# A change to a kernel

A Trainium2 kernel in Tile for eight cores. Each change is traced through the code before it is run; then its result is given, and at the end why.

## The inputs

From the reference program:

~~~python
kernel_name = 'mk_macaron_d2_jaxref_r8_62f761'
~~~

The reference program's inputs, by name, type and shape, before any split over the cores:

~~~text
L0_attn_x: bfloat16 [4, 512, 128]
L0_attn_qkv_w: bfloat16 [3072, 128]
L0_attn_out_w: bfloat16 [128, 1024]
L0_attn_bias_p: bfloat16 [16, 1, 1]
L0_attn_bias_a: bfloat16 [16, 1, 1]
L0_attn_rope_freqs: bfloat16 [32]
L0_ffn_gate_w: bfloat16 [32, 128]
L0_ffn_gate_b: bfloat16 [32]
L0_ffn_w1: bfloat16 [32, 129, 512]
L0_ffn_w2: bfloat16 [32, 513, 128]
L1_attn_Wq: bfloat16 [128, 128]
L1_attn_Wk: bfloat16 [128, 128]
L1_attn_Wv: bfloat16 [128, 128]
L1_attn_Wo: bfloat16 [128, 128]
L1_ffn_w_gate: bfloat16 [352, 128]
L1_ffn_w_up: bfloat16 [352, 128]
L1_ffn_w_down: bfloat16 [128, 352]
~~~

## The kernel

This version passes the check below. Parts that the changes do not touch are left out, as marked.

~~~python
import numpy as np
import concourse.bass as bass
from concourse.replica_groups import get_hbm_peer
from concourse import mybir
BF = mybir.dt.bfloat16
F32 = mybir.dt.float32
FR = mybir.dt.float32r
F16 = mybir.dt.float16
I32 = mybir.dt.int32
A = mybir.AluOpType
AF = mybir.ActivationFunctionType
AX = mybir.AxisListType
G = [list(range(8))]
EPS = 1e-5
MAGIC = 1.5 * 2.0**22
RTIE = 1.0 + 2.0**-21
def input_shard_spec():
    e8 = ("core_a", "core_b", "hbm")
    return {
        "L0_attn_x": (("core_a", "core_b"), None, None),
        "L0_attn_out_w": (None, "hbm"),
        "L0_attn_bias_p": ("hbm", None, None),
# ... lines 23 to 33 left out
def _consts():
# ... lines 35 to 61 left out
    p[1] = np.arange(512)
    return c, q.reshape(2, 2, 512), p
def kernel(tc, ins, outs):
    nc = tc.nc
    out = outs[0]
    V, S, T, P = nc.vector, nc.scalar, nc.tensor, nc.gpsimd
# ... lines 68 to 75 left out
    with contextlib.ExitStack() as es:
        cp = es.enter_context(tc.sbuf_pool(name="const", bufs=1))
        wp = es.enter_context(tc.sbuf_pool(name="work", bufs=1))
        ps_sc = es.enter_context(tc.psum_pool(name="ps_sc", bufs=2))
        ps_acc = es.enter_context(tc.psum_pool(name="ps_acc", bufs=1))
        ps_mm = es.enter_context(tc.psum_pool(name="ps_mm", bufs=1))
        def ct(shape, dt, name):
            return cp.tile(shape, dt, name=name)
        mmc = [0]
        def mm_tile(name="mm", dt=F32, slot=None):
            if slot is None:
                slot = mmc[0] % 2
                mmc[0] += 1
            return ps_mm.tile([128, 512 if dt == F32 else 1024], dt, name=name, tag="mm%d" % slot)
        def act_tables(set_id, ap):
            S.add_instruction(
                mybir.InstLoadActFuncSet(
                    act_func_set_id=set_id, name=nc.get_next_instruction_name(),
                    ins=[S.lower_ap(ap)], outs=[S.lower_ap(ap)],
                )
            )
        ET = mybir.EngineType
        es.enter_context(tc.manual_schedule(engines={ET.PE, ET.Activation, ET.DVE, ET.Pool}))
        fillers = []
        def F(n=1):
            for _ in range(n):
                if fillers:
                    fillers.pop(0)()
        pos = ct([128, 512], F32, "pos")
        P.iota(pos[:], [[1, 512]], base=0, channel_multiplier=0, allow_small_or_imprecise_dtypes=True)
        dist = wp.tile([128, 896], F32, name="dist", tag="ee", bufs=3)
# ... lines 107 to 110 left out
        S.dma_start(out=cst[:], in_=cst_d.ap())
# ... lines 112 to 133 left out
        pa = ct([128, 2, 8], BF, "pa")
        for j, nm_ in enumerate(("L0_attn_bias_p", "L0_attn_bias_a")):
            src = ins[nm_][:, 0, 0]
            S.dma_start(out=pa[:, j, :], in_=bass.AP(tensor=src.tensor, offset=src.offset, ap=[[0, 128], [1, 8]]))
# ... lines 138 to 184 left out
        Lt = wp.tile([128, 8, 896], F32, name="Lt", tag="lt")
        Et = wp.tile([128, 8, 512], F32, name="Et", tag="every")
        VH = ct([128, 4, 8, 128], FR, "VH")
        wT = ct([128, 3, 512], BF, "wT")
        wR = ct([128, 2, 512], BF, "wR")
        owT = ct([128, 4, 128], F32, "owT")
        ang = wp.tile([128, 512], F32, name="ang", tag="ta", bufs=2)
        nn = wp.tile([128, 512], F32, name="nn", tag="tb", bufs=2)
        RB = 1.5 * 2.0**23
        C1 = 6.28125
        C2 = float(2 * np.pi - C1)
        PI = 3.1415925
# ... lines 197 to 208 left out
        def R(n):
            for _ in range(n):
                if ropes:
                    ropes.pop(0)()
        def sines():
            act_tables(9, hg6[:])
            S.activation(cosT[:], nn[:], AF.Sin)
            S.activation(sinT[:], ang[:], AF.Sin)
            P.tensor_scalar(sinT[:], sinT[:], cst[:, 256:257], None, A.mult)
            act_tables(10, hg6[:])
        def bias_tables(h0, h1):
            for h in range(h0, h1):
                S.activation(Lt[:, h, :], dist[:], AF.Ln, scale=pac[:, 1, h : h + 1], bias=1.0)
        def bias_factors():
            for h in range(8):
                S.activation(Et[:, h, :], Lt[:, h, 256:768], AF.Exp, scale=pac[:, 2, h : h + 1])
        def w_transposes(j):
            ps = ps_sc.tile([128, 2048], BF, name="wtp", tag="sc")
            for t in range(4):
                T.transpose(ps[:, t * 128 : t * 128 + 128], wqkv[:, j, t, :] if j < 3 else owb[:, t, :], identb[:])
            if j == 3:
                V.tensor_copy(owT[:].rearrange("p t d -> p (t d)"), ps[:, 0:512])
                return
            V.tensor_copy(wT[:, j, :], ps[:, 0:512])
            if j < 2:
                src = wT[:, j, :].rearrange("p (h two f) -> p h two f", two=2, f=32)
                dst = wR[:, j, :].rearrange("p (h two f) -> p h two f", two=2, f=32)
                P.tensor_copy(dst[:, :, 0, :], src[:, :, 1, :])
# ... lines 237 to 242 left out
        def gram(j):
            gp = ps_sc.tile([128, 2, 512], F32, name="gram", tag="sc")[:, 0, :]
            for t in range(4):
                w_ = wT[:, j, t * 128 : t * 128 + 128]
                T.matmul(gp[:, t * 128 : t * 128 + 128], w_, w_, start=True, stop=True)
            gj = wp.tile([128, 512], F32, name="gj", tag="pt", bufs=4)
            S.activation(gj[:], gp, AF.Square, accum_out=gs[:, j : j + 1])
        def gram_flag():
            gp = ps_sc.tile([128, 2, 512], F32, name="gram", tag="sc")[:, 0, :]
            T.matmul(gp[:, 0:2], onesf[:], gs[:], start=True, stop=True)
            V.tensor_copy(g2[:], gp[:, 0:2])
            V.tensor_scalar(uns[:], g2[:, 0:1], g2[:, 1:2], float(30.0**4 / 2.0**16), A.mult, A.is_ge)
            V.tensor_copy(unsi[:], uns[:])
            V.tensor_scalar(safe8[:], uns[:], -0.125, 0.125, A.mult, A.add)
        def bias_params():
            V.tensor_scalar(pac[:, 0:2, :], pa[:], 0.01, None, A.max)
            V.tensor_scalar(pac[:, 2, :], pac[:, 0, :], -1.0, None, A.mult)
            V.tensor_scalar(pac[:, 0, :], pac[:, 0, :], -8.0, None, A.mult)
        x32 = ct([128, 4, 128], F32, "x32")
        V.tensor_copy(x32[:], xb[:])
        def layernorm(x, nt, xn):
            st = wp.tile([128, nt, 6], F32, name="lnst", tag="lnst")
            mv = wp.tile([128, nt, 2], F32, name="lnmv", tag="lnmv")
            for t in range(nt):
                V.bn_stats(st[:, t, :], x[:, t, :])
            for t in range(nt):
                V.bn_aggr(mv[:, t, :], st[:, t, :])
            rs = wp.tile([128, nt], F32, name="lnrs", tag="lnrs")
            S.activation(rs[:], mv[:, :, 1], AF.Ln, bias=epsc[:, 0:1])
            S.activation(rs[:], rs[:], AF.Exp, scale=-0.5)
            for t in range(nt):
                V.tensor_scalar(xn[:, t, :], x[:, t, :], mv[:, t, 0:1], rs[:, t : t + 1], A.subtract, A.mult)
        def transpose_split(xn, nt, xh, xl):
            ps = mm_tile("xT")
            for t in range(nt):
                T.transpose(ps[:, t * 128 : t * 128 + 128], xn[:, t, :], ident)
            S.copy(xh, ps[:, 0 : nt * 128])
            V.tensor_tensor(xl, ps[:, 0 : nt * 128], xh, A.subtract)
        def transpose_hi(xn, nt, xh):
            ps = mm_tile("xT", slot=1)
            for t in range(nt):
                T.transpose(ps[:, t * 128 : t * 128 + 128], xn[:, t, :], ident)
            S.copy(xh, ps[:, 0 : nt * 128])
            return ps
        def warm_up(n):
            wu = ps_acc.tile([128, 2, 512], F32, name="warm", tag="acc")
            for i in range(n):
                T.matmul(wu[:, i % 2, :], wT[:, 0, 0:128], wT[:, i % 3, :], start=True, stop=True)
        def quant(x, nb, np_, dst, floor, tag, xn=None, c=None, n0=0):
            am = wp.tile([np_, nb], F32, name="qam", tag=tag + "am")
            V.tensor_reduce(am[:], x, AX.X, A.max, apply_absolute_value=True)
            yield
            sc = wp.tile([np_, nb], F32, name="qsc", tag=tag + "sc")
            V.tensor_scalar(sc[:], am[:], 1.0 / 6.0, floor, A.mult, A.max)
            yield
            rs = wp.tile([np_, nb], F32, name="qrs", tag=tag + "rs")
            V.tensor_scalar(rs[:], sc[:], RTIE, None, A.mult)
            yield
            V.reciprocal(rs[:], rs[:])
            yield
            V.tensor_tensor(xn, x, rs[:].unsqueeze(2).to_broadcast([np_, nb, 16]), A.mult)
            yield
            V.tensor_scalar(c.bitcast(I32), xn.bitcast(I32), 0x7F800000, None, A.bitwise_and)
            yield
            V.tensor_scalar(c, c, 1.0, MAGIC, A.max, A.mult)
            yield
            V.tensor_tensor(xn, xn, c, A.add)
            yield
            V.tensor_tensor(xn, xn, c, A.subtract)
            yield
            V.tensor_tensor(dst, xn, sc[:].unsqueeze(2).to_broadcast([np_, nb, 16]), A.mult)
            yield
        bg = [iter(())]
        def B(n):
            for _ in range(n):
                next(bg[0], None)
        gwT = ct([128, 64], BF, "gwT")
        def prep_gate():
            ps = mm_tile("gwps", BF)
            T.transpose(ps[:, 0:32], gwb[:], identb[0:32, 0:32])
            V.tensor_copy(gwT[:].rearrange("p (l e) -> p l e", l=2), ps[:, 0:32].unsqueeze(1).to_broadcast([128, 2, 32]))
        def moe(xn, xh, xl, idx):
            lg = mm_tile("lg")
            T.matmul(lg[0:64, :], gwT[:], xh, start=True, stop=False)
            T.matmul(lg[0:64, :], gwT[:], xl, start=False, stop=True)
            F()
            v8 = wp.tile([64, 8], F32, name="v8", tag="v8")
            V.max(v8[:], lg[0:64, :])
            nm = wp.tile([64, 1], F32, name="nm", tag="nm")
            V.tensor_scalar(nm[:], v8[:, 0:1], -1.0, None, A.mult)
            ex = wp.tile([64, 2, 512], F32, name="ex", tag="av")[:, 0, :]
            sm = wp.tile([64, 1], F32, name="sm", tag="sm")
            S.activation(ex, lg[0:64, :], AF.Exp, bias=nm[:, 0:1], accum_out=sm[:])
            mk = wp.tile([64, 512], F32, name="mk", tag="mk")
            V.tensor_scalar(mk[:], lg[0:64, :], v8[:, 7:8], None, A.is_ge)
            F()
            rs = wp.tile([64, 1], F32, name="mrs", tag="mrs")
            V.reciprocal(rs[:], sm[:])
            M = wp.tile([64, 512], F32, name="M", tag="M")
            V.scalar_tensor_tensor(M[:], ex, rs[:, 0:1], mk[:], A.mult, A.mult)
            mt = mm_tile("mt")
            for t in range(4):
                T.transpose(mt[:, t * 32 : t * 32 + 32], M[0:32, t * 128 : t * 128 + 128], ident[0:32, 0:32])
            MT = wp.tile([128, 4, 32], F32, name="MT", tag="MT")
            V.tensor_copy(MT[:].rearrange("p t e -> p (t e)"), mt[:, 0:128])
            F()
            mg = mm_tile("mg")
            for t in range(4):
                T.matmul(mg[:, 0:32], xn[:, t, :], MT[:, t, :], start=(t == 0), stop=(t == 3))
            F()
            ms = wp.tile([128, 8, 4], F32, name="ms", tag="ms")
            V.tensor_copy(ms[:].rearrange("p a b -> p (a b)"), mg[:, 0:32])
            mr = wp.tile([128, 8, 4], F32, name="mr", tag="mr")
            with tc.collective(replica_groups=G, shared_outs=[mr[:]], sems=1, alternate_barrier_sems=True) as cc:
                inc = cc.remote_dma_broadcast_einops(mr[:], ms[:], remote_sem=cc.sems[0], rearrange="R P S F -> S P R F")
                F(2)
                hp = mm_tile("hp")
                for ec in range(16):
                    T.matmul(
                        hp[:, ec * 16 : ec * 16 + 16], b1sb[:, ec // 4, (ec % 4) * 128 : (ec % 4) * 128 + 128], onesz[:],
                        start=(ec == 0), stop=False, skip_group_check=True,
                    )
                cc.wait_inc(cc.sems[0], inc, acquire=[mr[:]])
            mhl = wp.tile([128, 4, 2, 8], F16, name="mhl", tag="mhl")
# ... lines 367 to 369 left out
            for ec in range(16):
                e, c = ec // 4, ec % 4
                T.matmul(
                    hp[:, ec * 16 : ec * 16 + 16], w1sb[:, e, c * 128 : c * 128 + 128],
                    mhl[:, e].rearrange("p a b -> p (a b)"), start=False, stop=(ec == 15), skip_group_check=True,
                )
            B(4)
            hs = wp.tile([128, 16, 8], F32, name="hs", tag="hs")
            V.tensor_reduce(hs[:], hp[:, 0:256].rearrange("p (a l r) -> p a r l", l=2, r=8), AX.X, A.add)
            hg = wp.tile([128, 16, 8], F32, name="hg", tag="hg")
# ... lines 380 to 382 left out
            hh = wp.tile([128, 16, 2, 8], F16, name="hh", tag="hh")
            V.tensor_copy(hh[:, :, 0, :], hg[:])
            V.tensor_tensor(hh[:, :, 1, :], hg[:], hh[:, :, 0, :], A.subtract)
            op = mm_tile("op")
            T.matmul(op[0:16, :], onesz[:], b2sb[:].rearrange("o e d -> o (e d)"), start=True, stop=False, skip_group_check=True)
            for e in range(4):
                for c in range(4):
                    T.matmul(
                        op[0:16, e * 128 : e * 128 + 128], hh[:, e * 4 + c].rearrange("p l r -> p (l r)"), w2sb[:, e, c, :],
                        start=False, stop=(e == 3 and c == 3), skip_group_check=True,
                    )
            osb = wp.tile([16, 512], F32, name="osb", tag="mk")
            V.tensor_copy(osb[:], op[0:16, :])
            oall = wp.tile([64, 128], F32, name="oall", tag="oall")
            with tc.collective(replica_groups=G, shared_outs=[oall[:]], sems=1, alternate_barrier_sems=True) as cc:
# ... lines 398 to 404 left out
                cc.wait_inc(cc.sems[0], inc, acquire=[oall[:]])
            return M, oall
        wall = ct([128, 8, 152], F32, "wall")
        wsrc = ct([128, 152], F32, "wsrc")
        def blocks(ap):
            return ap.rearrange("p (b s) -> p b s", s=16)
        def prep_weights():
            wa = wp.tile([128, 2, 512], F32, name="wa", tag="pt", bufs=4)
# ... lines 413 to 418 left out
            ps = ps_sc.tile([128, 2, 512], F32, name="wgp", tag="sc")[:, 0, :]
# ... lines 420 to 423 left out
            yield
            S.copy(wsrc[:, 0:88], ps[:, 0:88])
            for s_, n, c in ((0, 96, 88), (1, 80, 120)):
                S.copy(
                    wsrc[0:n, c : c + 32].rearrange("p (h o) -> p h o", h=2),
                    ps[0:n, c : c + 32].rearrange("p (o h) -> p h o", h=2),
# ... lines 430 to 445 left out
        def attn1_weights():
            P.tensor_copy(maskb[:], cst[:, 128:256])
            P.tensor_copy(grp8[:], cst[:, 260:388])
            P.memset(wqp[:], 0.0)
            for j in range(2):
                for g in range(2):
                    for l in range(3):
                        P.tensor_copy(
                            wqp[:, j, g, :].rearrange("p (i f) -> p i f", f=32)[:, :, 8 * l : 8 * l + 8],
                            wq1[:, j, g * 32 : g * 32 + 32].rearrange("p (i f) -> p i f", f=8),
                        )
            P.tensor_copy(wo1[:], wo1b[:])
        def value_ones():
            for t in range(4):
                P.tensor_copy(VH[:, t, :, 64:128], onesf[:, 0:64].unsqueeze(1).to_broadcast([128, 8, 64]))
# ... lines 461 to 473 left out
            inc = cc.remote_dma_broadcast_einops(wall[:], wsrc[:], remote_sem=cc.sems[0], repeat="R p f -> S p R f")
            cc.wait_inc(cc.sems[0], inc, acquire=[wall[:]])
        attn1_weights()
        yp = mm_tile("yp")
        for t in range(4):
            T.matmul(yp[:, t * 128 : t * 128 + 128], M[:, t * 128 : t * 128 + 128], oall[:], start=True, stop=True)
        xf = x32[:].rearrange("p t d -> p (t d)")
        V.scalar_tensor_tensor(xf, yp[:], 0.5, xf, A.mult, A.add)
        layernorm(x32, 4, xn)
        warm_up(10)
        xps = transpose_hi(xn, 4, xh[:])
        VL = wp.tile([128, 4, 8, 64], FR, name="VL", tag="vl8")
        def project_v(t, vp):
            T.matmul(vp, xh[:, t * 128 : t * 128 + 128], wT[:, 2, :], start=True, stop=False)
            T.matmul(vp, xl[:, t * 128 : t * 128 + 128], wT[:, 2, :], start=False, stop=True)
            vv = vp.rearrange("p (h f) -> p h f", f=64)
            S.copy(VH[:, t, :, 0:64], vv)
            return lambda: V.tensor_tensor(VL[:, t], vv, VH[:, t, :, 0:64].bitcast(F32), A.subtract)
        oT = wp.tile([128, 4, 512], F32, name="oT", tag="big8")
        halves = {}
        def project_mm(pr, j, a, slot=0):
            p_ = mm_tile("qa", slot=slot)
            T.matmul(p_[:], (wT, wR)[a][:, j, pr * 128 : pr * 128 + 128], xh[:], start=True, stop=True)
            return p_
        def project_rot(p_, j, a):
            t_ = wp.tile([128, 512], F32, name="ta", tag=("ta", "tb")[a], bufs=2)
            V.tensor_tensor(t_[:], p_[:], (cosT, sinT)[a][:], A.mult)
            if a == 0:
                halves[0] = t_
                return None
            qr = wp.tile([128, 512], FR, name="qr%d" % j, tag="qr%d" % j, bufs=2)
            P.tensor_tensor(qr[:], halves[0][:], t_[:], A.add)
            return qr
        def project(pr, j):
            project_rot(project_mm(pr, j, 0), j, 0)
            return project_rot(project_mm(pr, j, 1), j, 1)
        def attn0(true_max):
            yps = []
# ... lines 512 to 514 left out
            def row_max(pr):
                q_, k_ = rots[pr]
                if True:
                    mrow = wp.tile([1, 2, 512], F32, name="mrow", tag="rc")
                    mcol = wp.tile([128, 2, 4], F32, name="mcol", tag="mcol")
                    for i in range(2):
                        for t in range(4):
                            sc = ps_sc.tile([128, 2, 512], F32, name="scm", tag="sc")
# ... lines 523 to 526 left out
                            zz = wp.tile([128, 2, 512], F32, name="zm", tag="ee", bufs=3)
# ... lines 528 to 531 left out
                            V.tensor_reduce(mcol[:, i, t : t + 1], zz[:, 0, :], AX.X, A.max, negate=True)
                            mp = mm_tile("mp", slot=0)
                            T.transpose(mp[0:1, 0:128], mcol[:, i, t : t + 1], ident)
                            V.tensor_copy(mrow[:, i, t * 128 : t * 128 + 128], mp[0:1, 0:128])
                mrows[pr] = mrow
            def scores(pr, kt):
                if kt == 0 and true_max:
                    row_max(pr)
                q_, k_ = rots[pr]
                sc = ps_sc.tile([128, 2, 512], F32, name="sc", tag="sc")
                for i in range(2):
                    T.matmul(
                        sc[:, i, :], k_[64 * i : 64 * i + 64, kt * 128 : kt * 128 + 128], q_[64 * i : 64 * i + 64, :],
                        start=True, stop=not true_max, tile_position=(64 * i, 0), skip_group_check=true_max,
                    )
                    if true_max:
                        T.matmul(sc[:, i, :], onesf[0:1, :], mrows[pr][:, i, :], start=False, stop=True, skip_group_check=True)
                scs[pr, kt] = sc
            def probs(pr, kt):
                sc = scs[pr, kt]
                zz = wp.tile([128, 2, 512], F32, name="zz", tag="ee", bufs=3)
                pt = wp.tile([128, 2, 512], FR, name="pt", tag="pt", bufs=4)
                if kt == 1 and not true_max:
                    S.activation(zz[:], sc[:], AF.Exp, scale=safe8[:, 0:1])
                    P.tensor_tensor(pt[:], zz[:], Et[:, 2 * pr : 2 * pr + 2, :], A.mult)
                else:
                    for i in range(2):
                        h = 2 * pr + i
                        V.scalar_tensor_tensor(
                            zz[:, i, :], Lt[:, h, 384 - 128 * kt : 896 - 128 * kt], pac[:, 0, h : h + 1], sc[:, i, :], A.mult, A.add
                        )
                    S.activation(pt[:], zz[:], AF.Exp, scale=0.125 if true_max else safe8[:, 0:1])
                return pt
            def values(pr, kt, pt, acc, first, last):
                for i in range(2):
                    h = 2 * pr + i
                    T.matmul(acc[:, i, :], VH[:, kt, h, :], pt[:, i, :], start=first, stop=False, skip_group_check=True)
                    T.matmul(acc[0:64, i, :], VL[:, kt, h, :], pt[:, i, :], start=False, stop=last, skip_group_check=True)
            rcs = {}
            def normalize(pr, acc):
                rc = wp.tile([64, 2, 512], F32, name="rc", tag="rc")
                for i in range(2):
                    S.activation(rc[:, i, :], acc[64:128, i, :], AF.Ln)
                    S.activation(rc[:, i, :], rc[:, i, :], AF.Exp, scale=-1.0)
                    V.tensor_tensor(oT[64 * i : 64 * i + 64, pr, :], acc[0:64, i, :], rc[:, i, :], A.mult)
            def evacuate(pr, acc):
                av = wp.tile([128, 2, 512], F32, name="av", tag="av")
                S.copy(av[:], acc[:])
                rcs[pr] = av
            def normalize_sb(pr):
                av = rcs[pr]
                rc = wp.tile([64, 2, 512], F32, name="rc", tag="rc")
                S.activation(rc[:], av[64:128], AF.Ln)
                S.activation(rc[:], rc[:], AF.Exp, scale=-1.0)
                for i in range(2):
                    P.tensor_tensor(oT[64 * i : 64 * i + 64, pr, :], av[0:64, i, :], rc[:, i, :], A.mult)
            def out_proj(pr):
                if not yps:
                    yps.append(mm_tile("yo", slot=1))
                yp = yps[0]
                for t in range(4):
                    T.matmul(
                        yp[:, t * 128 : t * 128 + 128], oT[:, pr, t * 128 : t * 128 + 128], owT[:, pr, :],
                        start=(pr == 0 and t == 0), stop=(pr == 3), skip_group_check=True,
                    )
            if true_max:
                rots[0] = [project(0, j) for j in range(2)]
            else:
                V.tensor_tensor(xl[:], xps[:, 0:512], xh[:], A.subtract)
                rots[0] = []
                first = []
                for j in range(2):
                    p_ = ps_sc.tile([128, 2, 512], F32, name="qa0", tag="sc")
                    for a in range(2):
                        T.matmul(p_[:, a, :], (wT, wR)[a][:, j, 0:128], xh[:], start=True, stop=True)
                    first.append(p_)
                late = {}
                for t, slot in ((0, 0), (2, 1)):
                    late[t] = project_v(t, mm_tile("vp", slot=slot)[:])
                for j in range(2):
                    t_ = [wp.tile([128, 512], F32, name="ta", tag=("ta", "tb")[a], bufs=2) for a in range(2)]
                    for a in range(2):
                        V.tensor_tensor(t_[a][:], first[j][:, a, :], (cosT, sinT)[a][:], A.mult)
                    qr = wp.tile([128, 512], FR, name="qr%d" % j, tag="qr%d" % j, bufs=2)
                    (P if j == 0 else V).tensor_tensor(qr[:], t_[0][:], t_[1][:], A.add)
                    rots[0].append(qr)
            if true_max:
                units = [(pr, kt) for pr in range(4) for kt in range(4)]
                for pr in range(4):
                    acc = ps_acc.tile([128, 2, 512], F32, name="acc", tag="acc")
                    for kt in range(4):
                        scores(pr, kt)
                        values(pr, kt, probs(pr, kt), acc, kt == 0, kt == 3)
                    normalize(pr, acc)
                    out_proj(pr)
                    if pr < 3:
                        rots[pr + 1] = [project(pr + 1, j) for j in range(2)]
            else:
                units = [(pr, kt) for pr in range(4) for kt in (1, 0, 2, 3)]
                parts = [(pr, j, a) for pr in range(1, 4) for j in range(2) for a in range(2)]
                pmm = {}
                def part_mm(k):
                    if k < 12:
                        pmm[k] = project_mm(*parts[k])
                def part_rot(k):
                    if k < 12:
                        pr_, j_, a_ = parts[k]
                        q_ = project_rot(pmm[k], j_, a_)
                        if a_ == 1:
                            rots.setdefault(pr_, []).append(q_)
                scores(*units[0])
                scores(*units[1])
                late[0]()
                part_mm(0)
                vps = ps_acc.tile([128, 2, 512], F32, name="vps", tag="acc")
                pts = {}
                accs = {}
                for u in range(18):
                    if u == 0:
                        pts[0] = probs(*units[0])
                        for i, t in enumerate((1, 3)):
                            late[t] = project_v(t, vps[:, i, :])
                        k = 1
                        part_rot(0)
                        part_mm(1)
                    elif u < 16:
                        if u % 4 == 0:
                            part_rot(u + 3)
                            pts[u] = probs(*units[u])
                        else:
                            pts[u] = probs(*units[u])
                            for k in {1: (1, 2), 2: (3, 4)}.get(u, (u + 2, ) if u == 3 else (u + 3,)):
                                if u == 1 or u == 2:
                                    part_rot(k)
                                    if k % 2:
                                        part_mm(k + 1)
                                elif u == 3:
                                    part_rot(k)
                                    part_mm(6)
                                    part_rot(6)
                                else:
                                    part_rot(k)
                        if u == 1:
                            late[2]()
                            late[1]()
                        if u == 2:
                            late[3]()
                    if u % 4 == 2 and u > 4:
                        normalize_sb(u // 4 - 1)
                    w = u - 2
                    for w in (u - 2,) if u < 17 else (15,):
                        if w % 4 > 0 and w > 0:
                            pw = w // 4
                            if w % 4 == 1:
                                accs[pw] = ps_acc.tile([128, 2, 512], F32, name="acc", tag="acc")
                            values(pw, units[w][1], pts[w], accs[pw], w % 4 == 1, w % 4 == 3)
                            if w % 4 == 2:
                                values(pw, 1, pts[4 * pw], accs[pw], False, False)
                            if w % 4 == 3 and pw < 3:
                                evacuate(pw, accs[pw])
                    if u + 2 < 16:
                        scores(*units[u + 2])
                    if u > 0:
                        part_mm({1: 3, 2: 5, 3: 7}.get(u, u + 4))
                    if u % 4 == 0 and u >= 8:
                        out_proj(u // 4 - 2)
                normalize(3, accs[3])
                out_proj(3)
            V.tensor_copy(ysb[:], yps[0][:])
        ysb = wp.tile([128, 512], F32, name="ysb", tag="ysb")
        attn0(False)
        flag = nc.values_load(unsi[0:1, 0:1], min_val=0, max_val=1)
        with tc.If(flag > 0):
            attn0(True)
        def pair_exchange(dst, src, during=None):
            with tc.collective(replica_groups=G, shared_outs=[dst], sems=1, alternate_barrier_sems=True) as cc:
                for arm in tc.SwitchCoreId([ET.Pool], n=128):
                    peer = get_hbm_peer(arm.pa)
                    cc.remote_dma(
                        dst, src, remote_sem=cc.sems[0], pid=peer.peer_pid, routing_id=peer.peer_routing_id,
                        dma_engine_mask=peer.peer_dma_mask,
                    )
                if during:
                    during()
                cc.wait_inc(cc.sems[0], 16, acquire=[dst])
        ypart = wp.tile([128, 512], F32, name="ypart", tag="every")
        pair_exchange(ypart[:], ysb[:], lambda: V.tensor_tensor(xf, xf, ysb[:], A.add))
        V.tensor_tensor(xf, xf, ypart[:], A.add)
        l1b = wp.tile([128, 7168], FR, name="l1b", tag="lt")
        V1 = l1b[:, 0:4096].rearrange("p (t h f) -> p t h f", t=4, f=128)
        grp = l1b[:, 4096:4608].rearrange("p (i f) -> p i f", f=128)
        def attn1_pads():
            zr = wp.tile([128, 512], F32, name="zr", tag="ee", bufs=3)
            P.memset(zr[:], 0.0)
            for i in range(8):
                P.tensor_copy(l1b[:, 512 * i : 512 * i + 512], zr[:])
            b_ = V1[:, 0, 0, 64:80]
            for t in range(4):
                d_ = bass.AP(
                    tensor=b_.tensor, offset=b_.offset + 1024 * t, ap=[list(b_.ap[0]), [512, 2], [144, 4], [1, 16]]
                )
                P.tensor_copy(d_, onesf[:].rearrange("p (g i f) -> p g i f", g=2, f=16))
# ... lines 734 to 739 left out
        V.tensor_copy(Mo[:], M[:, bass.ds(half * 256, 256)])
        yp = mm_tile("yp2")
        for t in range(2):
            T.matmul(yp[:, t * 128 : t * 128 + 128], Mo[:, t * 128 : t * 128 + 128], oall[:], start=True, stop=True)
# ... lines 744 to 747 left out
        def ffn_tile(t, yp):
            st = wp.tile([128, 6], F32, name="lnst", tag="lnst%d" % t)
            mv = wp.tile([128, 2], F32, name="lnmv", tag="lnmv%d" % t)
            rs = wp.tile([128, 1], F32, name="lnrs", tag="lnrs%d" % t)
            V.bn_stats(st[:], xo[:, t, :])
            yield
            V.bn_aggr(mv[:], st[:])
            S.activation(rs[:], mv[:, 1:2], AF.Ln, bias=epsc[:, 0:1])
            S.activation(rs[:], rs[:], AF.Exp, scale=-0.5)
            yield
            V.tensor_scalar(xno[:, t, :], xo[:, t, :], mv[:, 0:1], rs[:], A.subtract, A.mult)
            yield
            xw = wp.tile([128, 3, 128], F32, name="xw", tag="xw%d" % t)
            yield from quant(
                blocks(xno[:, t, :]), 8, 128, blocks(xw[:, 2, :]), 1e-12, "x%d" % t, blocks(xw[:, 0, :]), blocks(xw[:, 1, :])
            )
            xp = mm_tile("xqT", slot=t)
            T.transpose(xp[:, 0:128], xw[:, 2, :], ident)
            xqT = wp.tile([128, 128], F32, name="xqTs", tag="xqTs%d" % t)
            S.copy(xqT[:], xp[:, 0:128])
            yield
            gu = ps_sc.tile([128, 2, 512], F32, name="gu", tag="sc")
# ... lines 770 to 772 left out
            th = wp.tile([128, 512], F32, name="th", tag="ta", bufs=2)
            S.activation(th[:, 0:352], gu[:, 0, 0:352], AF.Tanh, scale=0.5)
            yield
            a_ = wp.tile([128, 2, 512], F32, name="ffa", tag="pt", bufs=4)
            b_ = wp.tile([128, 2, 512], F32, name="ffb", tag="pt", bufs=4)
# ... lines 778 to 782 left out
            yield from quant(blocks(h), 22, 128, blocks(hq), 2e-12, "h%d" % t, blocks(hn), blocks(hc))
            hp = mm_tile("hqT", slot=t)
            parts = [(h_, s_, 96 - 16 * s_, 176 * h_ + 96 * s_) for h_ in range(2) for s_ in range(2)]
            for c, (h_, s_, n, i0) in enumerate(parts):
                T.transpose(hp[0:n, c * 128 : c * 128 + 128], hq[:, i0 : i0 + n], ident)
            hqT = wp.tile([128, 512], F32, name="hqTs", tag="tb", bufs=2)
            for s_, n in ((0, 96), (1, 80)):
                S.copy(
                    hqT[0:n, :].rearrange("p (h s q) -> p h s q", h=2, s=2)[:, :, s_],
                    hp[0:n, :].rearrange("p (h s q) -> p h s q", h=2, s=2)[:, :, s_],
                )
            yield
            for c, (h_, s_, n, i0) in enumerate(parts):
                o0 = 88 + 32 * s_ + 16 * h_
                T.matmul(
                    yp[:, t * 128 : t * 128 + 128], hqT[0:n, c * 128 : c * 128 + 128], wall[0:n, :, o0 : o0 + 16],
                    start=(c == 0 and t == 0), stop=(c == 3), skip_group_check=True,
                )
            yield
            V.scalar_tensor_tensor(xo[:, t, :], yp[:, t * 128 : t * 128 + 128], 0.25, xo[:, t, :], A.mult, A.add)
            yield
        def ffn():
            yp = ps_acc.tile([128, 2, 512], F32, name="ffy", tag="acc")[:, 0, :]
            tiles = [ffn_tile(t, yp) for t in range(2)]
            live = 2
            while live:
                live = 0
                for g_ in tiles:
                    live += next(g_, 0) is None
        ffn()
        act_tables(6, hg6[:])
# ... lines 814 to 816 left out
        xpart = wp.tile([128, 2, 256], F16, name="xpart", tag="every")
        def own_tokens():
            V.tensor_copy(xh[:, bass.ds(half * 256, 256)], xhl[:, 0, :])
            P.tensor_copy(xl[:, bass.ds(half * 256, 256)], xhl[:, 1, :])
        pair_exchange(xpart[:].rearrange("p l f -> p (l f)"), xhl[:].rearrange("p l f -> p (l f)"), own_tokens)
        V.tensor_copy(xh[:, bass.ds((1 - half) * 256, 256)], xpart[:, 0, :])
        S.copy(xl[:, bass.ds((1 - half) * 256, 256)], xpart[:, 1, :])
        yT = wp.tile([128, 2, 512], F32, name="yT", tag="vl8")
        qk1 = wp.tile([128, 2, 2, 512], FR, name="qk1", tag="big8")
# ... lines 826 to 832 left out
        for g in range(2):
            pq = ps_sc.tile([128, 2, 512], F32, name="pq", tag="sc")
            for j in range(2):
                T.matmul(pq[:, j, :], wqp[:, j, g, :], xh[:], start=True, stop=False)
                T.matmul(pq[:, j, :], wqp[:, j, g, :], xl[:], start=False, stop=False)
                T.matmul(pq[:, j, :], augw[:, j, g, :], augp[:], start=False, stop=True)
            pqs.append(pq)
        def v1_slots(g, l):
            b_ = V1[:, 0, 4 * g, 8 * l : 8 * l + 8]
            return bass.AP(tensor=b_.tensor, offset=b_.offset, ap=[list(b_.ap[0]), [1024, 4], [144, 4], [1, 8]])
        def split(g):
            hq_ = wp.tile([128, 2, 512], FR, name="hq_", tag="pt", bufs=4)
            S.copy(hq_[:], pqs[g][:])
            sq = wp.tile([128, 2, 512], FR, name="sq", tag="pt", bufs=4)
            S.activation(sq[:], hq_[:].bitcast(F32), AF.Square)
            for j in range(2):
                V.scalar_tensor_tensor(
                    qk1[:, g, j, :], hq_[:, j, :].bitcast(F32), cst[:, 257 + j : 258 + j], pqs[g][:, j, :], A.mult, A.add
                )
            return sq
        def norm_max(g, sq, nr, j0, j1):
            for j in range(j0, j1):
                T.matmul(nr[:, j - j0, :], grp8[:], sq[:, j, :], start=True, stop=True)
            V.tensor_reduce(nmx[:, g, j0:j1], nr[:, 0 : j1 - j0, :], AX.X, A.max)
        def unsafe_a(g):
            V.tensor_tensor(un1[:, g : g + 1], nmx[:, g, 0:1], nmx[:, g, 1:2], A.mult)
            V.tensor_scalar(un1[:, g : g + 1], un1[:, g : g + 1], 8.0 * 60.0**2, None, A.is_ge)
        def unsafe_b(g):
            fp_ = mm_tile("fp", slot=0)
            T.matmul(fp_[:, 0:1], onesf[:], un1[:, g : g + 1], start=True, stop=True)
            V.tensor_scalar(safe1[:, g : g + 1], fp_[:, 0:1], 0.5, IR8, A.is_lt, A.mult)
            V.tensor_copy(un2[:, g : g + 1], fp_[:, 0:1])
        sq0 = split(0)
        nr0 = ps_acc.tile([128, 2, 512], F32, name="nr", tag="acc")
        norm_max(0, sq0, nr0, 0, 2)
        unsafe_a(0)
        vp = mm_tile("v1p", slot=1)
        for t in range(4):
            T.matmul(vp[:, t * 64 : t * 64 + 64], xh[:, t * 128 : t * 128 + 128], wv1[:], start=True, stop=False)
            T.matmul(vp[:, t * 64 : t * 64 + 64], xl[:, t * 128 : t * 128 + 128], wv1[:], start=False, stop=True)
        vsrc = [vp[:, 0:256].rearrange("p (t g i f) -> p t g i f", t=4, g=2, f=8)[:, :, g] for g in range(2)]
        def values_in(g):
            S.copy(v1_slots(g, 0), vsrc[g])
            V.tensor_tensor(v1_slots(g, 1), vsrc[g], v1_slots(g, 0).bitcast(F32), A.subtract)
        sq1 = split(1)
# ... lines 878 to 880 left out
        def attn1(fast):
            zp = []
            units = [(g, kt, hs) for g in range(2) for kt in range(4) for hs in ((0, 1), (2, 3))]
            def scores(g, kt, hs):
                q0 = kt * 128
                n = 512 - q0
                sc = ps_sc.tile([128, 2, 512], F32, name="sc1", tag="sc")
                pl = sc[:, :, 0:n]
                for a, i in enumerate(hs):
                    T.matmul(
                        pl[:, a, :], qk1[32 * i : 32 * i + 32, g, 1, q0 : q0 + 128],
                        qk1[32 * i : 32 * i + 32, g, 0, q0:512], start=True, stop=False,
                        tile_position=(32 * i, 0), skip_group_check=True,
                    )
                for a in range(len(hs)):
                    T.matmul(pl[:, a, 0:128], identb[:], maskb[:], start=False, stop=True, skip_group_check=True)
                return pl
            def values(aa, g, kt, hs, p1):
                q0 = kt * 128
                for a, i in enumerate(hs):
                    T.matmul(
                        aa[:, g, q0:512], V1[:, kt, g * 4 + i, :], p1[:, a, :],
                        start=(kt == 0 and i == 0), stop=(kt == 3 and i == 3), skip_group_check=True,
                    )
            def normalize(g, aa):
                rc = wp.tile([64, 512], F32, name="rc1", tag="rc")
                S.activation(rc[:], aa[64:128, g, :], AF.Ln)
                S.activation(rc[:], rc[:], AF.Exp, scale=-1.0)
                V.tensor_tensor(yT[0:64, g, :], aa[0:64, g, :], rc[:], A.mult)
            def out_proj(g):
                if not zp:
                    zp.append(mm_tile("z1", slot=1))
                for t in range(4):
                    T.matmul(
                        zp[0][:, t * 128 : t * 128 + 128], yT[0:64, g, t * 128 : t * 128 + 128], wo1[0:64, g, :],
                        start=(g == 0 and t == 0), stop=(g == 1), skip_group_check=True,
                    )
            sq_ = [scores(*units[0]), scores(*units[1])]
            aa = ps_acc.tile([128, 2, 512], F32, name="aa", tag="acc")
            prev = None
            for u, (g, kt, hs) in enumerate(units):
                n = 512 - kt * 128
                pl = sq_.pop(0)
                pt = wp.tile([128, 2, 512], FR, name="p1", tag="ee", bufs=3)
                p1 = pt[:, :, 0:n]
                S.activation(p1, pl, AF.Exp, scale=safe1[:, g : g + 1] if fast else IR8)
                if u + 2 < 16:
                    sq_.append(scores(*units[u + 2]))
                if prev is not None:
                    values(*prev)
                if fast and u in (0, 1):
                    norm_max(1, sq1, mm_tile("nr1", slot=0)[:].unsqueeze(1), u, u + 1)
                if fast and u == 2:
                    unsafe_a(1)
                    unsafe_b(1)
                if u == 10:
                    normalize(0, aa)
                if u == 12:
                    out_proj(0)
                prev = (aa, g, kt, hs, p1)
            values(*prev)
            normalize(1, aa)
            out_proj(1)
            V.tensor_copy(zo[:].rearrange("p t d -> p (t d)"), zp[0][:, bass.ds((1 - half) * 256, 256)])
            S.copy(zw[:].rearrange("p t d -> p (t d)"), zp[0][:, bass.ds(half * 256, 256)])
        def subtract_max():
            mpad = wp.tile([128, 4, 128], F32, name="mpad", tag="ta", bufs=2)
            for g in range(2):
                V.memset(mpad[:], 0.0)
                for i in range(4):
                    for t in range(4):
                        n = t * 128 + 128
                        sc = ps_sc.tile([128, 2, 512], F32, name="scm", tag="sc")
                        T.matmul(
                            sc[:, 0, 0:n], qk1[32 * i : 32 * i + 32, g, 0, t * 128 : n], qk1[32 * i : 32 * i + 32, g, 1, 0:n],
                            start=True, stop=False, tile_position=(32 * i, 0), skip_group_check=True,
                        )
                        T.matmul(sc[:, 0, t * 128 : n], maskb[:], identb[:], start=False, stop=True, skip_group_check=True)
                        V.tensor_reduce(mpad[:, t, 32 * i + 27 : 32 * i + 28], sc[:, 0, 0:n], AX.X, A.max, negate=True)
                        V.tensor_copy(mpad[:, t, 32 * i + 28 : 32 * i + 29], mpad[:, t, 32 * i + 27 : 32 * i + 28])
# ... lines 961 to 963 left out
                mh = wp.tile([128, 512], FR, name="mh", tag="tb", bufs=2)
                S.copy(mh[:], mp[:])
                ml = wp.tile([128, 512], FR, name="ml", tag="tb", bufs=2)
                V.scalar_tensor_tensor(ml[:], mh[:].bitcast(F32), cst[:, 259:260], mp[:], A.mult, A.add)
                V.tensor_tensor(qk1[:, g, 0, :], qk1[:, g, 0, :].bitcast(F32), ml[:].bitcast(F32), A.add)
        zo = wp.tile([128, 2, 128], F32, name="zo", tag="ex")
        zw = wp.tile([128, 2, 128], F32, name="zw", tag="mk")
# ... lines 971 to 977 left out
        zpart = wp.tile([128, 256], F32, name="zpart", tag="every")
# ... lines 979 to 985 left out
        oall_ = wp.tile([128, 8, 256], BF, name="oall_", tag="every")
# ... lines 987 to 996 left out
~~~

## The check

Each version is built for the chip and then run in the instruction-level simulator with its race detector on. The run must end, and the outputs must be finite and agree with the reference within bounds. A version can fail by a data race, a semaphore race, a deadlock, NaN or inf, wrong values, a read of memory that it has not written, or a refusal by the build. The simulator fills memory that was never written with NaN and refuses most reads of bytes that still belong to an earlier tile. Tile gives a tile its slot at its first write; tiles of one tag take their slots in the order in which the code first writes them, while other ready work may be reordered; a deadlock over slots is found when the kernel is built. The race detector takes semaphore waits and drains, with what follows from them, as order. Queue order serves between TensorE's matmuls and transposes, except in the row-tile case below; on another engine it does not order a compute instruction's write after an earlier compute instruction's read, whatever the distance. It also counts as data races, when nothing orders them, two engines on one PSUM bank and 32-partition quadrant, reads included; two matmuls from different row tiles of one tiling mode into one bank and quadrant; and two Pool instructions in which different Q7 cores both read or both write the same 16 partitions, the cores being counted from each operand's start partition. A wait on an engine's compute instruction covers its earlier compute instructions. Most reads of SBUF or PSUM bytes last written under another tensor's name are refused, padding included.

## Change 1, to the kernel above

~~~diff
--- before.py
+++ after.py
@@ -284,10 +284,13 @@
                 T.transpose(ps[:, t * 128 : t * 128 + 128], xn[:, t, :], ident)
             S.copy(xh, ps[:, 0 : nt * 128])
             return ps
-        def warm_up(n):
-            wu = ps_acc.tile([128, 2, 512], F32, name="warm", tag="acc")
+        def warm_up(n, wu=None):
+            if wu is None:
+                wu = ps_acc.tile([128, 2, 512], F32, name="warm", tag="acc")[:, 0, :]
+            else:
+                wu = wu[:]
             for i in range(n):
-                T.matmul(wu[:, i % 2, :], wT[:, 0, 0:128], wT[:, i % 3, :], start=True, stop=True)
+                T.matmul(wu, wT[:, 0, 0:128], wT[:, i % 3, :], start=True, stop=True)
         def quant(x, nb, np_, dst, floor, tag, xn=None, c=None, n0=0):
             am = wp.tile([np_, nb], F32, name="qam", tag=tag + "am")
             V.tensor_reduce(am[:], x, AX.X, A.max, apply_absolute_value=True)
@@ -486,6 +489,7 @@
         def project_v(t, vp):
             T.matmul(vp, xh[:, t * 128 : t * 128 + 128], wT[:, 2, :], start=True, stop=False)
             T.matmul(vp, xl[:, t * 128 : t * 128 + 128], wT[:, 2, :], start=False, stop=True)
+        def values_high(t, vp):
             vv = vp.rearrange("p (h f) -> p h f", f=64)
             S.copy(VH[:, t, :, 0:64], vv)
             return lambda: V.tensor_tensor(VL[:, t], vv, VH[:, t, :, 0:64].bitcast(F32), A.subtract)
@@ -569,14 +573,16 @@
                     T.matmul(acc[0:64, i, :], VL[:, kt, h, :], pt[:, i, :], start=False, stop=last, skip_group_check=True)
             rcs = {}
             def normalize(pr, acc):
-                rc = wp.tile([64, 2, 512], F32, name="rc", tag="rc")
+                rc = [wp.tile([64, 512], F32, name="rc", tag=("ta", "tb")[i], bufs=2) for i in range(2)]
                 for i in range(2):
-                    S.activation(rc[:, i, :], acc[64:128, i, :], AF.Ln)
-                    S.activation(rc[:, i, :], rc[:, i, :], AF.Exp, scale=-1.0)
-                    V.tensor_tensor(oT[64 * i : 64 * i + 64, pr, :], acc[0:64, i, :], rc[:, i, :], A.mult)
+                    S.activation(rc[i][:], acc[64:128, i, :], AF.Ln)
+                for i in range(2):
+                    S.activation(rc[i][:], rc[i][:], AF.Exp, scale=-1.0)
+                    V.tensor_tensor(oT[64 * i : 64 * i + 64, pr, :], acc[0:64, i, :], rc[i][:], A.mult)
             def evacuate(pr, acc):
                 av = wp.tile([128, 2, 512], F32, name="av", tag="av")
-                S.copy(av[:], acc[:])
+                S.copy(av[:, 0, :], acc[:, 0, :])
+                V.tensor_copy(av[:, 1, :], acc[:, 1, :])
                 rcs[pr] = av
             def normalize_sb(pr):
                 av = rcs[pr]
@@ -607,7 +613,9 @@
                     first.append(p_)
                 late = {}
                 for t, slot in ((0, 0), (2, 1)):
-                    late[t] = project_v(t, mm_tile("vp", slot=slot)[:])
+                    vp = mm_tile("vp", slot=slot)[:]
+                    project_v(t, vp)
+                    late[t] = values_high(t, vp)
                 for j in range(2):
                     t_ = [wp.tile([128, 512], F32, name="ta", tag=("ta", "tb")[a], bufs=2) for a in range(2)]
                     for a in range(2):
@@ -646,55 +654,62 @@
                 vps = ps_acc.tile([128, 2, 512], F32, name="vps", tag="acc")
                 pts = {}
                 accs = {}
-                for u in range(18):
+                def do_values(w):
+                    pw = w // 4
+                    if w % 4 == 0:
+                        return
+                    if w % 4 == 1:
+                        accs[pw] = ps_acc.tile([128, 2, 512], F32, name="acc", tag="acc")
+                    values(pw, units[w][1], pts[w], accs[pw], w % 4 == 1, w % 4 == 3)
+                    if w % 4 == 2:
+                        values(pw, 1, pts[4 * pw], accs[pw], False, False)
+                early = {1: (1, 2), 2: (3, 4), 3: (5, 6)}
+                for u in range(16):
                     if u == 0:
                         pts[0] = probs(*units[0])
                         for i, t in enumerate((1, 3)):
-                            late[t] = project_v(t, vps[:, i, :])
-                        k = 1
+                            project_v(t, vps[:, i, :])
+                        for i, t in enumerate((1, 3)):
+                            late[t] = values_high(t, vps[:, i, :])
                         part_rot(0)
                         part_mm(1)
-                    elif u < 16:
-                        if u % 4 == 0:
+                    elif u % 4 == 0:
+                        part_rot(u + 3)
+                        pts[u] = probs(*units[u])
+                    else:
+                        pts[u] = probs(*units[u])
+                        if u in early:
+                            k0, k1 = early[u]
+                            part_rot(k0)
+                            part_mm(k1)
+                            part_rot(k1)
+                        else:
                             part_rot(u + 3)
-                            pts[u] = probs(*units[u])
-                        else:
-                            pts[u] = probs(*units[u])
-                            for k in {1: (1, 2), 2: (3, 4)}.get(u, (u + 2, ) if u == 3 else (u + 3,)):
-                                if u == 1 or u == 2:
-                                    part_rot(k)
-                                    if k % 2:
-                                        part_mm(k + 1)
-                                elif u == 3:
-                                    part_rot(k)
-                                    part_mm(6)
-                                    part_rot(6)
-                                else:
-                                    part_rot(k)
-                        if u == 1:
-                            late[2]()
-                            late[1]()
-                        if u == 2:
-                            late[3]()
+                    if u == 1:
+                        late[2]()
+                        late[1]()
+                    if u == 2:
+                        late[3]()
+                    if u % 4 == 1 and u > 4:
+                        evacuate(u // 4 - 1, accs[u // 4 - 1])
                     if u % 4 == 2 and u > 4:
                         normalize_sb(u // 4 - 1)
-                    w = u - 2
-                    for w in (u - 2,) if u < 17 else (15,):
-                        if w % 4 > 0 and w > 0:
-                            pw = w // 4
-                            if w % 4 == 1:
-                                accs[pw] = ps_acc.tile([128, 2, 512], F32, name="acc", tag="acc")
-                            values(pw, units[w][1], pts[w], accs[pw], w % 4 == 1, w % 4 == 3)
-                            if w % 4 == 2:
-                                values(pw, 1, pts[4 * pw], accs[pw], False, False)
-                            if w % 4 == 3 and pw < 3:
-                                evacuate(pw, accs[pw])
+                    if u % 4 == 0 and u > 0:
+                        do_values(u - 2)
+                        do_values(u - 1)
+                    elif u % 4 > 2:
+                        do_values(u - 2)
                     if u + 2 < 16:
                         scores(*units[u + 2])
                     if u > 0:
                         part_mm({1: 3, 2: 5, 3: 7}.get(u, u + 4))
-                    if u % 4 == 0 and u >= 8:
+                    if 0 < u < 4:
+                        warm_up((0, 5, 3, 2)[u], mm_tile("warm", slot=1))
+                    if u in (8, 12):
                         out_proj(u // 4 - 2)
+                do_values(14)
+                do_values(15)
+                out_proj(2)
                 normalize(3, accs[3])
                 out_proj(3)
             V.tensor_copy(ysb[:], yps[0][:])
~~~

### Trace

**Step 1. The hunks in order.**
- `warm_up(n, wu=None)`: without a tile it uses bank 0 of the `acc` tile; with one it writes that whole `mm` tile.
- `project_v` is cut in two: matmuls there, the `VH` copy and the deferred `VL` subtraction in `values_high`.
- `normalize`: one `rc` tile [64,2,512] becomes two [64,512] tiles with tags `ta` and `tb`; both Ln come before the Exp.
- `evacuate`: ScalarE copies half 0 of `acc`, VectorE half 1.
- The first V projections (t = 0, 2) use the two calls.
- Main loop: 16 trips, `do_values`, a new place for `evacuate`, `warm_up` into slot 1 for u = 1, 2, 3, and a tail after the loop.

**Step 2. Warm-up operands.** The first call, `warm_up(10)`, gives [128,512] F32, one 2 KiB bank; stationary `wT[:, 0, 0:128]` and moving `wT[:, i % 3, :]` are bf16 and filled by `w_transposes`. No instruction reads the product, so the unwritten second half of that `acc` tile is harmless. `mm_tile("warm", slot=1)` with the F32 default is also [128,512]. Both outputs are legal.

**Step 3. Can the new warm tiles stall on tag `mm1`?** The tag has one slot. Its holders in order are `xps`, `vp` for t=2, then three warm tiles, then `yo` at u=8. `xps` is last read by `V.tensor_tensor(xl[:], xps...)`, ahead of the projections. `vp` t=2 is last read by `late[2]()` at u=1.
At u=1 the VectorE queue holds probs(1), rot(1), rot(2), `late[2]`, `late[1]`. rot(2) needs part_mm(2), which stands on TensorE ahead of the warm matmuls. TensorE at u=1 runs part_mm(2), scores(3), part_mm(3), then five warm matmuls that wait for `late[2]`. No instruction before `late[2]` needs the warm matmuls, so there is no cycle. The later warm tiles have only TensorE accessors. `yo` is first written by `out_proj(0)` at u=8 with `start=(pr == 0 and t == 0)`, and no warm tile follows u=3, so its accumulation is not disturbed.

**Step 4. The split of `project_v`.** At u=0 four matmuls fill `vps[:, 0, :]` and `vps[:, 1, :]`, two separate banks, and then two ScalarE copies read them. Does each read follow its writer? `values_high(t, vps[:, i, :])` receives the same view as `project_v`, so the true dependency is visible. The closure returned keeps `vv`, now computed inside `values_high`. `late[1]` runs at u=1 and `late[3]` at u=2. For t = 0, 2 the same `vp` goes to both calls. `xl` is written by VectorE earlier in the code. This closes.

**Step 5. Part indices.** u=1: rot 1, mm 2, rot 2, mm 3. u=2: rot 3, mm 4, rot 4, mm 5. u=3: rot 5, mm 6, rot 6, mm 7. u=4: rot 7, mm 8. u=5: rot 8, mm 9. u=8: rot 11; `if k < 12` stops the rest. Every rot follows its mm, and each `mm0` tile is read before the next is written. `scores(*units[4])` at u=2 needs `rots[1]`, complete with rot 3 in the same trip. `scores(8)` at u=6 needs rot 7 from u=4. `scores(12)` at u=10 needs rot 11 from u=8. The `qr0` tile of pair 2 is written at u=3, after pair 0's last scores at u=1; pair 3's at u=6, after pair 1's last at u=5.

**Step 6. Is each value product issued once, after its inputs?** u=3: w=1. u=4: w=2 (with pts[0]) and w=3. u=7: 5. u=8: 6, 7. u=11: 9. u=12: 10, 11. u=15: 13. Tail: 14, 15. For each pair that is four key tiles, `first` at w%4==1 and `last` at w%4==3. For w=2, `units[2]` is kt=2 and the extra call takes kt=1 with pts[0]. `VL[:, 0]` to `VL[:, 3]` are all written by u=2, before w=1 at u=3. Numerically this is the earlier sum, in the same order.

**Step 7. Probability slots, four of tag `pt`.** Does pts[4] wait on something behind it? At u=4 tiles 0, 1, 2, 3 have been written; do_values(1) at u=3 was the last reader of pts[1], so a slot frees without pts[4]. Even if it had to be pts[0]'s slot, do_values(2) needs only pts[2] and pts[0], and TensorE meets nothing dependent on pts[4] before it. At u=8 pts[5] is already released by do_values(5) at u=7; u=12 likewise with pts[9]. pts[5] to pts[7] find 0, 2, 3 released at u=4. At the tail 12 to 15 fill four slots. No deadlock.

**Step 8. The accumulator, one slot.** `vps` is released after `late[3]` at u=2; accs[0] starts at u=3. It finishes at u=4 and is evacuated at u=5; accs[1] starts at u=7. Then 8 / 9 / 11 and 12 / 13 / 15 repeat that pattern. Evacuation never comes before `last`. ScalarE and VectorE have nothing ahead of the u=5 copies that needs accs[1], so TensorE's wait at u=7 is met.

**Step 9. Do the two evacuating engines collide?** `acc[:, 0, :]` and `acc[:, 1, :]` are 512 F32 each, hence one 2 KiB bank each. The Trainium skill's PSUM page says that accesses by different engines collide only in the same bank and quadrant; here the banks differ. VectorE may read PSUM and write SBUF, F32 throughout. The writes to `av` are disjoint. `normalize_sb(0)` at u=6 reads both halves, so it depends on both writers. The next `av` at u=9 needs the Pool reads of u=6 to finish; VectorE's half, too, is a write into the reused slot and relies on Tile's slot release, which covers the tile's accessors and not one engine.

**Step 10. `normalize`.** `rc[i]` has partitions 0-63 fully written by Ln from `acc[64:128, i, :]`, then Exp in place, then read; nothing unwritten is read. Tags `ta` and `tb` have two slots of [128,512] F32, so no space is added. In the fast path their last users are rot 10 and rot 11, whose Pool add precedes. In the true-max path each project finishes with its `ta` and `tb` before `normalize`, and after it the next pair's projections take free slots. `mrow` keeps tag `rc` and no longer shares it with this routine's tile. ScalarE and VectorE on one `acc` bank touch quadrants 2-3 and 0-1 respectively, and the multiply waits for Exp anyway.

**Step 11. Output projection.** out_proj(0) at u=8 follows normalize_sb(0) at u=6; out_proj(1) at u=12 follows u=10; the tail's out_proj(2) follows u=14; out_proj(3) follows `normalize(3, accs[3])`. `stop=(pr == 3)` comes last, and then `ysb` is copied. All four slices of `oT` are written before they are read.

**Step 12. Weighing.** Partly left-out lines such as row_max do not decide the changed accesses. The riskiest new access is VectorE's `V.tensor_copy(av[:, 1, :], acc[:, 1, :])` beside ScalarE's copy; separate banks and `av`'s slot release close it. The warm tile in `mm1` closes on `late[2]()` being issued before it. No fault was found, so the forecast is that the version passes.

Verdict before the run: it passes the check (chance of passing: 87 in 100).

### Result

The version passed the check.

## Why change 1 passed

A near version deadlocked:

~~~text
concourse.bass_interp.DeadlockException: Deadlock detected!
Tile warm_582 (needed by I-583, InstMatmult from kernel.py::293) is waiting for a slot of tag 'mm1' of pool 'ps_mm' (bufs=1); all of that tag's slots are held by vp_539.
If the tiles on a line above must be live at the same time, raise bufs= for their tag or give some of them another tag.
Core 0, ins I-584, InstMatmult from kernel.py::293 deadlocked waiting for instruction I-583, InstMatmult from kernel.py::293 to start in instruction I-584
Core 0, ins I-585, InstMatmult from kernel.py::293 deadlocked waiting for instruction I-584, InstMatmult from kernel.py::293 to start in instruction I-585
[cut]
~~~

From that version to this one:

~~~diff
--- before.py
+++ after.py
@@ -704,6 +704,6 @@
                     if u > 0:
                         part_mm({1: 3, 2: 5, 3: 7}.get(u, u + 4))
-                    if u < 4:
-                        warm_up((4, 3, 3, 2)[u], mm_tile("warm", slot=1))
+                    if 0 < u < 4:
+                        warm_up((0, 5, 3, 2)[u], mm_tile("warm", slot=1))
                     if u in (8, 12):
                         out_proj(u // 4 - 2)
~~~

The riskiest addition is `mm_tile("warm", slot=1)`. Tag `mm1` has one slot, still held by the V projection's `vp` until `late[2]()` reads it at u=1. PE, Activation, DVE and Pool run in written order under `tc.manual_schedule`, so a warm matmul that waits for the slot blocks every later TensorE instruction.

In this version `if 0 < u < 4:` puts the first warm tile at the end of trip 1. By then TensorE has issued `part_mm(2)`, `scores(*units[3])` and `part_mm(3)`, and nothing that VectorE needs before `late[2]()` lies behind the warm matmuls. The slot is freed, five matmuls run, and the warm tiles of u=2 and u=3 wait only on TensorE's own accesses.

The near version's `if u < 4:` opened a warm tile at u=0. Its message names that wait: `warm_582` for tag `mm1`, "held by vp_539" (the t=2 tile, the only `vp` given slot 1). The rest of the cycle follows from the code: `late[2]()` stands behind `part_rot(2)` on VectorE, that needs `part_mm(2)`, and `part_mm(2)` stands behind the warm matmuls on TensorE. The deciding rule, a tile waits until its slot's holder is released, is in the message; the engine order is in the code.

The trace in hindsight. The forecast was right. Step 3 decided it: it listed the `mm1` holders, put `late[2]()` behind rot(2), and checked that part_mm(2) stands on TensorE ahead of the warm matmuls, the very order that the near version broke. The recount of step 5 (rot 11 at u=8), step 6 (products 14 and 15 in the tail) and step 7 (a `pt` slot free before pts[4], from product 1 at u=3) agrees with the code. The pass settles the builder's and simulator's view of the split evacuation in step 9 and the tile tags in step 10; a run on a chip is not run. Step 3 rested on no left-out line.

To carry over. When a filler matmul takes a tile from a one-slot tag under a fixed schedule, find the instruction that releases the current holder, and check that nothing ahead of it on its engine needs work queued behind the filler.
